# A change to a kernel

A Trainium2 kernel in raw Bass. Each change is traced through the code before it is run; then its result is given, and at the end why.

## The inputs

From the reference program:

~~~python
kernel_name = 'mk_xattn_seq_d1_seqx_r2_5eebc4'
~~~

The reference program's inputs, by name, type and shape:

~~~text
x: float32 [2, 2048, 512]
ctx_768: float32 [2, 77, 384]
mask_BxS2_if1: int32 [2, 77]
L0_xattn_Wq: float32 [512, 4096]
L0_xattn_Wk: float32 [384, 4096]
L0_xattn_Wv: float32 [384, 4096]
L0_xattn_Wo: float32 [4096, 512]
L0_xattn_gamma: float32 [512]
L0_xattn_beta: float32 [512]
~~~

## The kernel

This version passes the check below. Parts that the changes do not touch are left out, as marked.

~~~python
from contextlib import ExitStack
import concourse.bass as bass
from concourse import mybir
F32 = mybir.dt.float32
F32R = mybir.dt.float32r
I32 = mybir.dt.int32
ALU = mybir.AluOpType
ACT = mybir.ActivationFunctionType
AX_X = mybir.AxisListType.X
P = 128
BANK = 512
EPS = 1e-5
# ... lines 13 to 15 left out
class Shapes:
    def __init__(self, x_tiles, ctx_t, w_proj, w_out, mask):
# ... lines 18 to 21 left out
        self.toks = ctx_t.shape[2]
        self.batches, self.keys = mask.shape
        self.heads = w_proj.shape[0]
        self.dim = w_proj.shape[2] * P
        self.dim_t = self.dim // P
        self.row = self.heads * self.keys
        self.half = self.row // 2
        self.key_t = -(-self.row // P)
        self.per_batch = self.tiles // self.batches
        assert self.toks == self.batches * self.keys and self.half <= BANK and self.heads % 2 == 0
        assert 2 * self.toks <= BANK and self.model <= BANK and self.dim_t == self.model_t == 4
        assert self.batches == 2
    def key_rows(self, j):
        return min(P, self.row - j * P)
def transposes_during(s):
    plan, j = [], 0
    for h in range(s.heads + 1):
        ready = []
        while j < s.key_t and j * P + s.key_rows(j) <= s.keys * h:
            ready += [(j, b) for b in range(s.batches)]
# ... lines 42 to 44 left out
def build(nc, x_tiles, x_rows, ctx_t, wk, wq_t, wv, wo, mask, gamma, beta, out):
    s = Shapes(x_tiles, ctx_t, wk, wo, mask)
    T, H, USES = s.tiles, s.heads, 2 * s.heads
    W_RING, XT_RING, X_RING, OUT_RING = 3, 2, 3, 3
    CHUNK = 2
# ... lines 50 to 56 stand in the diff
    T1, T2, T4, T3 = range(4)
# ... lines 58 to 64 stand in the diff
    groups = [g for part in plan for g in part]
    group_no = {g: n for n, g in enumerate(groups)}
    with ExitStack() as stack:
        def sb(name, shape, dt=F32):
            return stack.enter_context(nc.sbuf_tensor(name, shape, dt))
        def sem(name):
            return stack.enter_context(nc.semaphore(name))
        ctx_sb = sb("ctx_sb", [P, s.ctx_t, s.toks])
        with ExitStack() as split:
            ctx_split = split.enter_context(nc.sbuf_tensor("ctx_split", [P, s.ctx_t, 2 * s.toks], F32R))
        t_lo1 = sb("t_lo1", [P, 3, KT, s.half], F32R)
# ... lines 76 to 78 left out
        mask_sb = sb("mask_sb", [P, s.toks], I32)
        mask_low = sb("mask_low", [P, s.toks])
# ... lines 81 to 84 left out
        with ExitStack() as late:
            def lt(name, shape, dt=F32):
                return late.enter_context(nc.sbuf_tensor(name, shape, dt))
            xo_lo0 = lt("xo_lo0", [P, 7, KT, P], F32R)
            x_sum = lt("x_sum", [P, 4, KT, P])
            xo_hi0 = lt("xo_hi0", [P, 7, KT, P], F32R)
            xo_lo1 = lt("xo_lo1", [P, 7, KT, P], F32R)
            lt("gap0", [P, 256])
            xo_hi1 = lt("xo_hi1", [P, 7, KT, P], F32R)
            lt("gap1", [P, 256])
            mask_bias = lt("mask_bias", [P, s.batches, s.half])
# ... lines 96 to 98 left out
        with ExitStack() as raw:
            w_proj_sb = [raw.enter_context(nc.sbuf_tensor(f"w_proj{n}", [P, s.dim_t, s.ctx_t, P], F32))
                         for n in range(W_RING)]
            w_out_sb = [raw.enter_context(nc.sbuf_tensor(f"w_out{n}", [P, s.model_t, s.dim_t, P], F32))
                        for n in range(W_RING)]
        w_proj_lo = [sb(f"w_proj_lo{n}", [P, s.dim_t, s.ctx_t, P], F32R) for n in range(W_RING)]
        w_out_lo = [sb(f"w_out_lo{n}", [P, s.model_t, s.dim_t, P], F32R) for n in range(W_RING)]
        with ExitStack() as values:
            v_t0 = values.enter_context(nc.sbuf_tensor("v_t0", [P, s.dim_t, s.toks], F32))
            values.enter_context(nc.sbuf_tensor("gap6", [P, s.dim_t, s.toks], F32))
            v_t = [v_t0, values.enter_context(nc.sbuf_tensor("v_t1", [P, s.dim_t, s.toks], F32))]
        kv_t = [sb(f"kv_t{n}", [P, s.dim_t, 2 * s.toks], F32R) for n in range(2)]
        with ExitStack() as spare:
# ... lines 112 to 129 stand in the diff
        sb("gap2", [P, 288])
        prob1 = sb("prob1", [P, s.row])
        neg_max = [sb(f"neg_max{n}", [P, H]) for n in range(2)]
        sums = [sb(f"sums{n}", [P, H]) for n in range(2)]
        inv_sums = sb("inv_sums", [P, H])
# ... lines 135 to 138 left out
        with nc.sbuf_tensor("w_out_hi0", [P, s.model_t, s.dim_t, P], F32R) as w_out_hi0, \
                nc.sbuf_tensor("vw_t", [P, s.model_t, s.batches, s.row], F32) as vw_t:
            w_out_hi = [w_out_hi0, w_out_hi1]
        c2 = sb("c2", [P, s.row])
        u2_w2 = sb("u2_w2", [P, 2, s.half])
        u2, w2 = u2_w2[:, 0, :], u2_w2[:, 1, :]
# ... lines 145 to 151 stand in the diff
        centred = [sb(f"centred{n}", [P, s.model]) for n in range(2)]
        out_sb = [sb(f"out_sb{n}", [P, s.model]) for n in range(OUT_RING)]
        var_eps = [var_eps0, sb("var_eps1", [P, 1])]
        rstd = [rstd0, sb("rstd1", [P, 1])]
        stats_last = sb("stats_last", [P, 2, 6])
        pairs = [stack.enter_context(nc.psum_tensor(f"pair{n}", [P, 2, 512], F32)) for n in range(4)]
# ... lines 158 to 164 left out
        ps_proj = pairs[0:2]
        ps_outp = pairs[2:4]
        def ps_vw(h, b):
            return (ps_proj[1] if h < H - 1 else ps_proj[0] if h < H else ps_outp[1])[:, b, :]
        ld_ctx, ld_mask, ld_gamma, ld_beta = sem("ld_ctx"), sem("ld_mask"), sem("ld_gamma"), sem("ld_beta")
        ld_first = [sem(f"ld_first{n}") for n in range(s.dim_t)]
        ld_second = [sem(f"ld_second{n}") for n in range(s.dim_t)]
        ld_third = [sem(f"ld_third{n}") for n in range(2)]
        ld_w_proj = [sem(f"ld_w_proj{n}") for n in range(W_RING)]
        ld_w_out = [sem(f"ld_w_out{n}") for n in range(W_RING)]
        ld_xt = [sem(f"ld_xt{n}") for n in range(XT_RING)]
        ld_x = [sem(f"ld_x{n}") for n in range(X_RING)]
        stored = [sem(f"stored{n}") for n in range(OUT_RING)]
        stored_last = sem("stored_last")
        pe_proj, pe_outp, pe_vw = sem("pe_proj"), sem("pe_outp"), sem("pe_vw")
        pe_pt, pe_out = sem("pe_pt"), sem("pe_out")
        pe_last, pe_prod = sem("pe_last"), sem("pe_prod")
        act_ctx_hi, act_p_hi, act_o_hi = sem("act_ctx_hi"), sem("act_p_hi"), sem("act_o_hi")
        act_kv_hi, act_a_hi, act_vw_t, act_vw_hi = sem("act_kv_hi"), sem("act_a_hi"), sem("act_vw_t"), sem("act_vw_hi")
        act_exp, act_pt_hi = sem("act_exp"), sem("act_pt_hi")
        act_scaled, act_t_hi, act_xo_hi, act_s1 = sem("act_scaled"), sem("act_t_hi"), sem("act_xo_hi"), sem("act_s1")
        act_x = sem("act_x")
        act_exp_a, act_seed, pe_open = sem("act_exp_a"), sem("act_seed"), sem("pe_open")
        dve_mask, dve_ctx_lo, dve_o_lo = sem("dve_mask"), sem("dve_ctx_lo"), sem("dve_o_lo")
        dve_kv_lo, dve_rest = sem("dve_kv_lo"), sem("dve_rest")
        dve_a_lo, dve_vw_lo = sem("dve_a_lo"), sem("dve_vw_lo")
        dve_max, dve_inv, dve_prob = sem("dve_max"), sem("dve_inv"), sem("dve_prob")
# ... lines 192 to 202 stand in the diff
        def halves_of(t):
            return t.rearrange("p (a n) -> p a n", a=2)
        def use(n, ring):
            return DMA_INC * (n // ring + 1)
        def first(pair):
            return pair[:, :, 0:s.toks]
        def second(pair):
            return pair[:, :, s.toks:2 * s.toks]
        def by_batch(ap):
            return ap.rearrange("p m (b k) -> p m b k", b=s.batches)
# ... lines 213 to 216 left out
        def half_cols(w, half):
            return w[:, 2 * half:2 * half + 2, :, :]
        def block_of(chunk, tile, half):
            cols = slice(half * KT * P, (half + 1) * KT * P)
            return xt_in[chunk % XT_RING][:, tile, cols].rearrange("p (k q) -> p k q", q=P)
        def right(a, b, half, cols):
            return a[:, half * KT:(half + 1) * KT, b, cols * s.half:(cols + 1) * s.half]
        def t_at(t, a, n, b):
            return right(a, b, 0, 1) if n == T3 else t[b][:, n, :, :]
        def whole(u):
# ... lines 227 to 236 stand in the diff
            return kv_full[u] if u < FULL_OUT else v_t[u % 2][:, :, :]
        def nth_product(p, n):
            return PRODUCTS * p + n
        def s3_done(p):
            return nth_product(p, 5 if p < 2 else 4)
        def c11_done(p):
            return nth_product(p, 4 if p < 2 else 5)
        def use_w_out(u):
# ... lines 245 to 269 stand in the diff
        block = stack.enter_context(nc.Block())
        @block.sync
        def _(sp):
            xt_v = x_tiles.rearrange("t p k q -> p t (k q)")
            x_v = x_rows.rearrange("(t p) n -> p t n", p=P)
            def load_xt(c):
                if c < XT_RING:
                    sp.wait_ge(act_t_hi, len(T_PARTS))
                    sp.wait_ge(dve_t_lo, len(T_PARTS))
# ... lines 279 to 282 left out
                sp.dma_start(xt_in[c % XT_RING][:, :, :], xt_v[:, CHUNK * c:CHUNK * (c + 1), :])\
# ... lines 284 to 289 left out
            def load_w_proj(u):
                src = (wk, wv)[u // H][u % H]
                if u >= W_RING:
                    sp.wait_ge(pe_proj, 2 * (u - W_RING + 1))
                if u == 0:
                    for m in range(1, s.dim_t, 2):
                        sp.dma_start(tile_cols(w_proj_sb[0], m), tile_cols(src, m)).then_inc(ld_first[m], DMA_INC)
                elif u == 1:
                    for m in range(1, s.dim_t, 2):
                        sp.dma_start(tile_cols(w_proj_sb[1], m), tile_cols(src, m)).then_inc(ld_second[m], DMA_INC)
                else:
                    sp.dma_start(w_proj_sb[u % W_RING][:, :, :, :], src).then_inc(ld_w_proj[u % W_RING], DMA_INC)
            def load_w_out(u):
                src = (wq_t, wo)[u // H][u % H]
                if u >= W_RING:
                    sp.wait_ge(pe_outp, 2 * (u - W_RING + 1))
                if u == 0:
                    for half in range(2):
                        sp.dma_start(half_cols(w_out_sb[0], half), half_cols(src, half)).then_inc(ld_third[half], DMA_INC)
                else:
                    sp.dma_start(w_out_sb[u % W_RING][:, :, :, :], src).then_inc(ld_w_out[u % W_RING], DMA_INC)
            sp.dma_start(ctx_sb[:, :, :], ctx_t).then_inc(ld_ctx, DMA_INC)
            load_w_proj(0)
            for u in range(USES):
                if u + 1 < USES:
# ... lines 315 to 323 left out
            sp.wait_ge(pe_outp, 2 * USES)
            for c in range(X_RING):
                load_x(c)
            for i in range(T + OUT_RING):
# ... lines 328 to 336 left out
                elif t >= 0:
# ... lines 338 to 346 left out
        def _(pe):
            def short_product(pair, bank, w_hi, w_lo, moving, m, tiles):
                steps = [(w, n, k) for k in range(tiles) for w, n in ((w_hi, 2 * s.toks), (w_lo, s.toks))]
# ... lines 350 to 353 left out
                return mm
            def full_product(pair, bank, w, moving, m, tiles):
                for k in range(tiles):
                    mm = pe.matmul(pair[:, bank, 0:s.toks], w[:, m, k, :], moving[:, k, 0:s.toks],
# ... lines 358 to 366 stand in the diff
            def project_full(u):
                for m in range(s.dim_t):
                    half = m // 2
                    if u < 2:
                        pe.wait_ge((ld_first, ld_second)[u][m], DMA_INC)
                    elif m == 0:
                        pe.wait_ge(ld_w_proj[u % W_RING], use_w_proj(u))
                    if m % 2 == 0 and u > 0:
                        wait_kv(u - 1, half)
                    if m == 2 and u > H + 1:
                        pe.wait_ge(dve_vw_lo, sum(len(part) for part in plan[:u - 1 - H]))
                    mm = full_product(ps_proj[half], m % 2, w_proj_sb[u % W_RING], ctx_sb, m, s.ctx_t)
                    if m % 2:
                        mm.then_inc(pe_proj, 1)
            def project(u):
                for m in range(s.dim_t):
# ... lines 383 to 387 left out
                    mm = short_product(ps_proj[half], m % 2, w_proj_hi[u % 2], w_proj_lo[u % W_RING],
# ... lines 389 to 391 left out
            def wait_out(u, half):
                if u < H:
                    pe.wait_ge(dve_a_lo, 2 * u + half + 1)
                elif whole_out(u):
                    pe.wait_ge(act_vw_t, 2 * (u - H) + half + 1)
                else:
                    pe.wait_ge(dve_vw_sum, summed_before(u) + half + 1)
            def out_product_full(u):
                wait_kv(u, 1)
                for m in range(s.model_t):
# ... lines 402 to 404 left out
                    elif m == 0:
                        pe.wait_ge(ld_w_out[u % W_RING], use_w_out(u))
                    if u > 0 and m % 2 == 0:
                        wait_out(u - 1, half)
                    mm = full_product(ps_outp[half], m % 2, w_out_sb[u % W_RING], value_of(u), m, s.dim_t)
# ... lines 410 to 413 left out
                    if m == 1 and u == USES - 1:
                        open_bank_a()
            def out_product(u):
                wait_kv(u, 1)
                for m in range(s.model_t):
# ... lines 419 to 425 stand in the diff
                    if m % 2:
                        mm.then_inc(pe_outp, 1)
                    if m == 2 and u >= H:
                        transpose_vw(u - H)
            def transpose_vw(h):
                for j, b in plan[h]:
                    n, rows = group_no[j, b], s.key_rows(j)
                    pe.wait_ge(act_vw_t, 2 * h)
                    pe.wait_ge(dve_vw_sum, summed_before(H + h))
# ... lines 435 to 438 left out
                    elif h == H - 1:
                        wait_kv(USES - 1, 0)
# ... lines 441 to 444 left out
            def product(p, bank, left, right_hi, right_lo, begin=True):
                hi, lo = xo_hi[p % 2], xo_lo[p % 2]
                passes = [(hi, right_hi), (hi, right_lo), (lo, right_hi)]
                for k in range(KT):
                    for n, (xs, r) in enumerate(passes):
                        mm = pe.matmul(bank[:, 0:s.half], xs[:, left, k, :], r[:, k, :],
                                       start=(begin and k == 0 and n == 0),
                                       stop=(k == KT - 1 and n == len(passes) - 1),
                                       skip_group_check=not begin)
                mm.then_inc(pe_prod, 1)
            def open_bank_a():
                wait_kv(USES - 1, 1)
                pe.wait_ge(dve_vw_lo, sum(len(part) for part in plan[:H - 1]))
                pe.matmul(bank_a[:, 0:s.half], ones[:, 0:P], ones[:, 0:s.half], start=True, stop=True)\
                  .then_inc(pe_open, 1)
            def first_products(p):
                b = batch_of(p)
                if p == 0:
                    pe.wait_ge(act_t_hi, len(T_PARTS))
                    pe.wait_ge(dve_t_lo, len(T_PARTS))
# ... lines 465 to 467 left out
                product(p, bank_a, A11, right(a_hi, b, 0, 0), right(a_lo, b, 0, 0), False)
# ... lines 469 to 472 left out
                product(p, bank_b, S2, t_at(t_hi, a_hi, T2, b), t_at(t_lo, a_lo, T2, b))
                if p == 0:
                    transpose_vw(H)
                    pe.wait_ge(dve_vw_lo, sum(len(part) for part in plan[:H]))
                product(p, bank_d, S1, t_at(t_hi, a_hi, T1, b), t_at(t_lo, a_lo, T1, b))
            def product_on_a(p):
                b = batch_of(p)
                pe.wait_ge(act_s1, p + 1)
                product(p, bank_a, A12, right(a_hi, b, 1, 0), right(a_lo, b, 1, 0), False)
            def product_s3(p):
# ... lines 483 to 486 left out
                product(p, bank_b, S3, t_at(t_hi, a_hi, T3, b), t_at(t_lo, a_lo, T3, b))
# ... lines 488 to 503 left out
            def out_rows(i):
# ... lines 505 to 508 left out
                hi, lo = pt_hi[i % 2], pt_lo[i % 2]
# ... lines 510 to 516 left out
            def last_out_rows():
# ... lines 518 to 520 left out
                hi, lo = pt_hi[LAST % 2], pt_lo[LAST % 2]
# ... lines 522 to 574 left out
        def _(act):
            for w, ld, to in ((wk[0], ld_first, w_proj_sb[0]), (wk[1], ld_second, w_proj_sb[1])):
                for m in range(0, s.dim_t, 2):
                    act.dma_start(tile_cols(to, m), tile_cols(w, m)).then_inc(ld[m], DMA_INC)
            act.dma_start(mask_sb[:, :], mask.rearrange("b k -> (b k)").partition_broadcast(P)).then_inc(ld_mask, DMA_INC)
            def round_ctx():
                act.wait_ge(ld_ctx, DMA_INC)
                act.activation(ctx_split[:, :, 0:s.toks], ctx_sb[:, :, :], ACT.Copy).then_inc(act_ctx_hi, 1)
            def round_w_proj(u):
                act.wait_ge(ld_w_proj[u % W_RING], use_w_proj(u))
                if u >= FULL_PROJ + 2:
                    act.wait_ge(pe_proj, 2 * (u - 1))
                for half in range(2):
                    act.activation(half_cols(w_proj_hi[u % 2], half), half_cols(w_proj_sb[u % W_RING], half),
                                   ACT.Copy).then_inc(act_p_hi, 1)
            def round_w_out(u):
                act.wait_ge(ld_w_out[u % W_RING], use_w_out(u))
                if u > FULL_OUT:
                    act.wait_ge(pe_outp, 2 * (u - 1))
                for half in range(2):
                    act.activation(half_cols(w_out_hi[u % 2], half), half_cols(w_out_sb[u % W_RING], half),
                                   ACT.Copy).then_inc(act_o_hi, 1)
            def round_kv(u):
                if u >= 2:
                    act.wait_ge(pe_outp, 2 * (u - 1))
                to = value_of(u) if whole_out(u) else kv_t[u % 2]
                for half in range(2):
                    act.wait_ge(pe_proj, 2 * u + half + 1)
                    act.activation(to[:, 2 * half:2 * half + 2, 0:s.toks], first(ps_proj[half]),
                                   ACT.Copy, scale=kv_scale[u]).then_inc(act_kv_hi, 1)
            def take_out_product(u, half):
                act.wait_ge(pe_outp, 2 * u + half + 1)
                to, done = (a_hi, act_a_hi) if u < H else (vw_t, act_vw_t)
                act.activation(head_cols(to, half, u % H), by_batch(first(ps_outp[half])), ACT.Copy).then_inc(done, 1)
            def split_vw(h):
                for j, b in plan[h]:
                    rows = s.key_rows(j)
                    act.wait_ge(pe_vw, group_no[j, b] + 1)
                    if rows < P:
                        act.wait_ge(dve_pad, 2 * s.batches)
                    act.activation(vw_hi[0:rows, b, j, :], ps_vw(h, b)[0:rows, 0:s.model], ACT.Copy)\
                       .then_inc(act_vw_hi, 1)
            def seed(p):
                if p == 0:
                    act.wait_ge(pe_open, 1)
                    act.wait_ge(dve_rows, s.batches)
                else:
                    act.wait_ge(act_exp_a, p)
                act.activation(bank_a[:, 0:s.half], mask_bias[:, batch_of(p), :], ACT.Copy).then_inc(act_seed, 1)
# ... lines 624 to 637 left out
            def exps_second(p):
                i = 2 * p + 1
                act.wait_ge(dve_max, i + 1)
                for h in range(H):
                    cols = slice(h * s.keys, (h + 1) * s.keys)
                    e = act.activation(prob[i % 2][:, cols], c2[:, cols], ACT.Exp,
# ... lines 644 to 651 stand in the diff
                if p >= 2:
                    act.wait_ge(pe_prod, PRODUCTS * (p - 1))
                elif p == 1:
                    act.wait_ge(pe_outp, 2 * (USES - 2))
                else:
                    act.wait_ge(pe_proj, 2 * (USES - 1))
                act.activation(xo_hi[p % 2][:, A11:A12 + 1, :, :],
                               xt_in[c % XT_RING][:, 0, :].rearrange("p (b k q) -> p b k q", b=2, q=P),
                               ACT.Copy).then_inc(act_xo_hi, 1)
                act.activation(xo_hi[p % 2][:, A22, :, :], block_of(c, 1, 1), ACT.Copy).then_inc(act_xo_hi, 1)
            def round_sums(p):
                act.wait_ge(pool_sum, 4 * p + 2)
                act.activation(xo_hi[p % 2][:, S1:S2 + 1, :, :], x_sum[:, 0:2, :, :], ACT.Copy).then_inc(act_xo_hi, 1)
                act.wait_ge(pool_sum, 4 * p + 4)
                act.activation(xo_hi[p % 2][:, S3:S4 + 1, :, :], x_sum[:, 2:4, :, :], ACT.Copy).then_inc(act_xo_hi, 1)
            def copy_s1(p):
# ... lines 668 to 670 left out
                act.activation(s1[:, :], bank_a[:, 0:s.half], ACT.Copy).then_inc(act_s1, 1)
            def split_pt(i):
# ... lines 673 to 675 left out
                act.activation(pt_hi[i % 2][:, :, :], pt_blocks, ACT.Copy).then_inc(act_pt_hi, 1)
            def scale(i):
# ... lines 678 to 680 left out
                act.activation(c, c, ACT.Copy, scale=rstd[i % 2][:, 0:1]).then_inc(act_scaled, 1)
            def scale_first_half(i):
# ... lines 683 to 685 left out
                act.activation(c, c, ACT.Copy, scale=rstd[i % 2][:, 0:1]).then_inc(act_scaled, 1)
            def last_x():
# ... lines 688 to 691 left out
                act.activation(last_ab, halves_of(x_in[c % X_RING][:, LAST % CHUNK, :]), ACT.Copy).then_inc(act_x, 1)
            round_ctx()
            round_kv(0)
            for u in range(USES):
                if u + 1 < USES:
                    round_kv(u + 1)
# ... lines 698 to 709 stand in the diff
                    round_sums(0)
                elif u == USES - 1:
                    round_blocks(1)
                take_out_product(u, 0)
                if u == USES - 1:
# ... lines 715 to 724 stand in the diff
            split_vw(H)
            exps_first(0)
            copy_s1(1)
            exps_second(0)
# ... lines 729 to 759 left out
        def _(dve):
            for v in (vw_hi, vw_lo):
                for b in range(s.batches):
                    dve.memset(v[PAD_FROM:P, b, s.key_t - 1, :].bitcast(F32), 0.0).then_inc(dve_pad, 1)
            def split_ctx():
                dve.wait_ge(act_ctx_hi, 1)
                dve.tensor_tensor(ctx_split[:, :, s.toks:2 * s.toks], ctx_sb[:, :, :],
                                  ctx_split[:, :, 0:s.toks].bitcast(F32), ALU.subtract).then_inc(dve_ctx_lo, 1)
            def bias_of_mask():
                dve.wait_ge(ld_mask, DMA_INC)
                dve.tensor_scalar(mask_low[:, :], mask_sb[:, :], 0.0, HALF_LOWEST, ALU.is_equal, ALU.mult)\
# ... lines 771 to 776 stand in the diff
                       .then_inc(dve_o_lo, 1)
            rests = [0]
            def next_rest():
                rests[0] += 1
                return rest[rests[0] % 2]
            def split_kv(u):
                for half in range(2):
                    tiles = kv_t[u % 2][:, 2 * half:2 * half + 2, :]
                    dve.wait_ge(act_kv_hi, 2 * u + half + 1)
                    if whole(u):
                        dve.scalar_tensor_tensor(out=tiles[:, :, s.toks:2 * s.toks], in0=first(ps_proj[half]),
                                                 scalar=kv_scale[u], in1=tiles[:, :, 0:s.toks].bitcast(F32),
                                                 op0=ALU.mult, op1=ALU.subtract).then_inc(dve_kv_lo, 1)
                        continue
                    r = next_rest()
                    dve.scalar_tensor_tensor(out=r[:, :, :], in0=first(ps_proj[half]), scalar=kv_scale[u],
                                             in1=tiles[:, :, 0:s.toks].bitcast(F32), op0=ALU.mult,
                                             op1=ALU.subtract).then_inc(dve_rest, 1)
                    dve.wait_ge(dve_rest, rests[0])
# ... lines 796 to 806 stand in the diff
                    dve.wait_ge(act_a_hi, 2 * u + half + 1)
                    dve.tensor_tensor(head_cols(a_lo, half, u), by_batch(first(pair)),
                                      head_cols(a_hi, half, u).bitcast(F32), ALU.subtract).then_inc(dve_a_lo, 1)
                else:
                    r = by_batch(next_rest()[:, :, :])
                    dve.wait_ge(act_a_hi, 2 * u + half + 1)
                    dve.tensor_tensor(r, by_batch(first(pair)), head_cols(a_hi, half, u).bitcast(F32), ALU.subtract)\
                       .then_inc(dve_rest, 1)
                    dve.wait_ge(dve_rest, rests[0])
                    dve.tensor_tensor(head_cols(a_lo, half, u), by_batch(second(pair)), r, ALU.add)\
                       .then_inc(dve_a_lo, 1)
            def add_out_product(u, half):
                cols = head_cols(vw_t, half, u - H)
                dve.wait_ge(act_vw_t, 2 * (u - H) + half + 1)
                dve.tensor_tensor(cols, by_batch(second(ps_outp[half])), cols, ALU.add).then_inc(dve_vw_sum, 1)
            def split_vw(h, batches=range(s.batches)):
                for j, b in plan[h]:
                    if b not in batches:
                        continue
                    rows = s.key_rows(j)
                    dve.wait_ge(act_vw_hi, group_no[j, b] + 1)
                    if rows < P:
                        dve.wait_ge(dve_pad, 2 * s.batches)
                    dve.tensor_tensor(vw_lo[0:rows, b, j, :], ps_vw(h, b)[0:rows, 0:s.model],
                                      vw_hi[0:rows, b, j, :].bitcast(F32), ALU.subtract).then_inc(dve_vw_lo, 1)
            def bias_rows():
                dve.wait_ge(pe_outp, 2 * (USES - 1))
                dve.wait_ge(dve_mask, 1)
                for b in range(s.batches):
# ... lines 836 to 858 stand in the diff
                add_w2(p)
            def add_u2(p):
                dve.wait_ge(pe_prod, PRODUCTS * p + 2)
                dve.wait_ge(act_s1, p + 1)
                if p > 0:
                    dve.wait_ge(dve_comb, COMBINED * p)
                dve.tensor_tensor(u2, bank_b[:, 0:s.half], s1[:, :], ALU.add).then_inc(dve_comb, 1)
            def add_w2(p):
                dve.wait_ge(pe_prod, PRODUCTS * p + 3)
                dve.wait_ge(dve_comb, COMBINED * p + 1)
                dve.tensor_tensor(w2, bank_d[:, 0:s.half], u2, ALU.add).then_inc(dve_comb, 1)
            def combine_c22(p):
# ... lines 871 to 874 left out
                dve.tensor_tensor(c2[:, s.half:s.row], bank_b[:, 0:s.half], w2, ALU.add).then_inc(dve_comb, 1)
            def max_of(to, src, heads):
                return dve.tensor_reduce(to, src.rearrange("p (h k) -> p h k", h=heads), AX_X, ALU.max, negate=True)
# ... lines 878 to 883 left out
            def combine_c12(p):
                a = 2 * p
                dve.wait_ge(pe_prod, PRODUCTS * p + 6)
                dve.tensor_tensor(c12[:, :], bank_d[:, 0:s.half], w2, ALU.add).then_inc(dve_comb, 1)
                dve.wait_ge(dve_comb, COMBINED * p + 4)
                max_of(neg_max[a % 2][:, H // 2:H], c12[:, :], H // 2).then_inc(dve_max, 1)
            def combine_c21(p):
                a = 2 * p
                dve.wait_ge(pe_prod, PRODUCTS * p + 7)
                dve.tensor_tensor(c2[:, 0:s.half], bank_b[:, 0:s.half], u2, ALU.add).then_inc(dve_comb, 1)
# ... lines 894 to 906 left out
            def split_pt(i):
                dve.wait_ge(act_pt_hi, i + 1)
                dve.tensor_tensor(pt_lo[i % 2][:, :, :], pt_blocks, pt_hi[i % 2][:, :, :].bitcast(F32),
                                  ALU.subtract).then_inc(dve_pt_lo, 1)
            def residual(i):
# ... lines 912 to 918 left out
                dve.tensor_tensor(y, ps_out[:, i % 2, 0:s.model], x_in[c % X_RING][:, i % CHUNK, :], ALU.add)\
# ... lines 920 to 931 left out
            def add_eps(i):
# ... lines 933 to 936 left out
                dve.tensor_scalar(var_eps[i % 2][:, :], mv[:, 1:2], EPS, None, ALU.add).then_inc(dve_ve, 1)
            def centre(i, y):
# ... lines 939 to 941 left out
                dve.scalar_tensor_tensor(out=centred[i % 2][:, :], in0=y, scalar=mv[:, 0:1], in1=gamma_sb[:, :],
                                         op0=ALU.subtract, op1=ALU.mult).then_inc(dve_centred, 1)
            def finish(i, cols):
                last = i % OUT_RING
                dve.wait_ge(pool_rstd, i + 1)
                dve.wait_ge(dve_centred, i + 1)
                dve.wait_ge(stored[last], DMA_INC * (i // OUT_RING))
                dve.scalar_tensor_tensor(out=out_sb[last][:, cols], in0=centred[i % 2][:, cols],
                                         scalar=rstd[i % 2][:, 0:1], in1=beta_sb[:, cols], op0=ALU.mult,
                                         op1=ALU.add).then_inc(dve_last, 1)
# ... lines 952 to 954 left out
            def last_centre():
# ... lines 956 to 960 left out
                dve.scalar_tensor_tensor(out=halves_of(centred[LAST % 2][:, :]), in0=last_ab, scalar=mv[:, 0:1],
                                         in1=halves_of(gamma_sb[:, :]), op0=ALU.subtract, op1=ALU.mult)\
                   .then_inc(dve_centred, 1)
            split_ctx()
            bias_of_mask()
# ... lines 966 to 1010 stand in the diff
            max_c11(0)
            combine_c22(0)
            combine_c12(0)
            combine_c21(0)
# ... lines 1015 to 1065 left out
        def _(pool):
# ... lines 1067 to 1077 left out
            def shift(i):
# ... lines 1079 to 1081 left out
                pool.tensor_tensor(out_sb[i % OUT_RING][:, :], centred[i % 2][:, :], beta_sb[:, :], ALU.add)\
                    .then_inc(pool_out, 1)
            def shift_first_half(i):
                pool.wait_ge(act_scaled, i + 1)
                pool.wait_ge(stored[i % OUT_RING], DMA_INC * (i // OUT_RING))
                pool.tensor_tensor(out_sb[i % OUT_RING][:, 0:COLS], centred[i % 2][:, 0:COLS], beta_sb[:, 0:COLS],
                                   ALU.add).then_inc(pool_out, 1)
            def block_sums(p):
# ... lines 1090 to 1094 left out
                if p == 0:
                    pool.wait_ge(pe_proj, 2 * (USES - 2))
# ... lines 1097 to 1099 left out
                pool.tensor_tensor(sum1, a21, a22, ALU.add).then_inc(pool_sum, 1)
                pool.wait_ge(pool_sum, 4 * p + 1)
                pool.tensor_tensor(sum2, sum1, a11, ALU.subtract).then_inc(pool_sum, 1)
                pool.tensor_tensor(sum3, a11, a21, ALU.subtract).then_inc(pool_sum, 1)
                pool.wait_ge(pool_sum, 4 * p + 2)
                pool.tensor_tensor(sum4, a12, sum2, ALU.subtract).then_inc(pool_sum, 1)
            def split_block(p, block, count, rounded):
# ... lines 1107 to 1109 left out
                elif p == 1:
                    pool.wait_ge(pe_outp, 2 * USES)
                else:
                    pool.wait_ge(pe_proj, 2 * USES)
                pool.wait_ge(act_xo_hi, SPLITS * p + rounded)
                src = xt_in[c % XT_RING][:, 0, :].rearrange("p (b k q) -> p b k q", b=2, q=P) if count == 2 \
                    else block_of(c, 1, 1).unsqueeze(1)
                blocks = slice(block, block + count)
                pool.tensor_tensor(xo_lo[p % 2][:, blocks, :, :], src, xo_hi[p % 2][:, blocks, :, :].bitcast(F32),
                                   ALU.subtract).then_inc(pool_xo_lo, 1)
            def split_sums(p, block, rounded):
                pool.wait_ge(act_xo_hi, SPLITS * p + rounded)
# ... lines 1122 to 1133 stand in the diff
            split_sums(0, S3, 4)
            split_block(0, A22, 1, 2)
            pool.wait_ge(ld_beta, DMA_INC)
            for p in range(NPAIRS):
                a = 2 * p
# ... lines 1139 to 1154 left out
            for i in range(T - 4, T):
# ... lines 1156 to 1158 left out
                elif i < LAST:
                    shift_first_half(i)
def kernel(x, ctx_768, mask_BxS2_if1, L0_xattn_Wq, L0_xattn_Wk, L0_xattn_Wv, L0_xattn_Wo, L0_xattn_gamma,
# ... lines 1162 to 1165 left out
    batches, queries, model = x.shape
    _, keys, ctx_width = ctx_768.shape
# ... lines 1168 to 1176 left out
    arrays = {
        "x_tiles": x.reshape(batches * queries // P, P, model // P, P).transpose(0, 3, 2, 1),
        "x_rows": x.reshape(batches * queries, model),
        "ctx_t": ctx.reshape(batches * keys, ctx_width // P, P).transpose(2, 1, 0),
# ... lines 1181 to 1192 left out
    out = nc.dram_tensor("out", (batches * queries, model), F32, kind="ExternalOutput").ap()
    build(nc, out=out, **aps)
    result = run_bass_kernel_spmd(nc, [arrays], core_ids=[0])
    return result.results[0]["out"].reshape(batches, queries, model)
~~~

## The check

Each version is built for the chip and then run in the instruction-level simulator with its race detector on. The run must end, and the outputs must be finite and agree with the reference within bounds. A version can fail by a data race, a semaphore race, a deadlock, NaN or inf, wrong values, a read of memory that it has not written, or a refusal by the build. The simulator fills memory that was never written with NaN and refuses most reads of bytes that still belong to an earlier tile. The race detector takes semaphore waits and drains, with what follows from them, as order. Queue order serves between TensorE's matmuls and transposes, except in the row-tile case below; on another engine it does not order a compute instruction's write after an earlier compute instruction's read, whatever the distance. It also counts as data races, when nothing orders them, two engines on one PSUM bank and 32-partition quadrant, reads included; two matmuls from different row tiles of one tiling mode into one bank and quadrant; and two Pool instructions in which different Q7 cores both read or both write the same 16 partitions, the cores being counted from each operand's start partition. A wait on an engine's compute instruction covers its earlier compute instructions. Most reads of SBUF or PSUM bytes last written under another tensor's name are refused, padding included.

## Change 1, to the kernel above

~~~diff
--- before.py
+++ after.py
@@ -50,7 +50,8 @@
     CHUNKS = T // CHUNK
     WARM_UP = 8
     FULL_PROJ, FULL_OUT = 3, 2
-    SPLIT_VALUES = (H, *range(H + 4, USES - 1))
+    SPLIT_VALUES = range(H, USES - 1)
+    POOL_HALVES = ((H + 1, 0), (H + 1, 1), (H + 2, 0), (H + 2, 1), (H + 3, 1))
     FROM_FULL = H + 2
     NPAIRS = T // 2
     A11, A12, A22, S1, S2, S3, S4 = range(7)
@@ -58,7 +59,7 @@
     PRODUCTS, SPLITS, COMBINED = 7, 4, 5
     KT = s.model_t // 2
     T_STEPS = {T1: 3, T2: 5, T4: 7, T3: 10}
-    T_PARTS = [(n, b) for n in (T1, T2, T4, T3) for b in range(s.batches)]
+    T_PARTS = [(n, b) for b in range(s.batches) for n in (T1, T2, T4, T3)]
     t_no = {part: n + 1 for n, part in enumerate(T_PARTS)}
     assert CHUNK == 2 and s.per_batch % 2 == 0
     plan = transposes_during(s)
@@ -112,18 +113,24 @@
             t_tmp3 = spare.enter_context(nc.sbuf_tensor("t_tmp3", [P, KT, s.half], F32))
         rest = [sb(f"rest{n}", [P, 2, s.toks]) for n in range(2)]
         with ExitStack() as spare:
-            t_tmp4 = [spare.enter_context(nc.sbuf_tensor(f"t_tmp4_{b}", [P, KT, s.half], F32)) for b in range(s.batches)]
+            kv_full1 = spare.enter_context(nc.sbuf_tensor("kv_full1", [P, s.dim_t, s.toks], F32))
         w_out_hi1 = sb("w_out_hi1", [P, s.model_t, s.dim_t, P], F32R)
         a_hi = sb("a_hi", [P, s.model_t, s.batches, s.row], F32R)
         a_lo = sb("a_lo", [P, s.model_t, s.batches, s.row], F32R)
         vw_hi = sb("vw_hi", [P, s.batches, s.key_t, s.model], F32R)
         vw_lo = sb("vw_lo", [P, s.batches, s.key_t, s.model], F32R)
+        with ExitStack() as spare:
+            t_tmp_x = [spare.enter_context(nc.sbuf_tensor(f"t_tmp_x{b}", [P, KT, s.half], F32)) for b in range(s.batches)]
+            t_tmp_z0 = spare.enter_context(nc.sbuf_tensor("t_tmp_z0", [P, KT, s.half], F32))
         xt_in = [sb(f"xt_in{n}", [P, CHUNK, s.model]) for n in range(XT_RING)]
         with ExitStack() as early:
             w_proj_hi = [early.enter_context(nc.sbuf_tensor(f"w_proj_hi{n}", [P, s.dim_t, s.ctx_t, P], F32R))
                          for n in range(2)]
         t_hi0 = sb("t_hi0", [P, 3, KT, s.half], F32R)
         t_lo0 = sb("t_lo0", [P, 3, KT, s.half], F32R)
+        with ExitStack() as spare:
+            spare.enter_context(nc.sbuf_tensor("gap7", [P, T4, KT, s.half], F32))
+            t_tmp_z1 = spare.enter_context(nc.sbuf_tensor("t_tmp_z1", [P, KT, s.half], F32))
         t_hi1 = sb("t_hi1", [P, 3, KT, s.half], F32R)
         t_hi, t_lo = [t_hi0, t_hi1], [t_lo0, t_lo1]
         c12 = sb("c12", [P, s.half])
@@ -145,7 +152,7 @@
         prob = [sb("prob0", [P, s.row]), prob1]
         assert s.dim_t * s.toks == s.row
         kv_full = [prob1[:, :].rearrange("p (m k) -> p m k", m=s.dim_t),
-                   t_tmp4[0][:, :, :].rearrange("p a n -> p (a n)").rearrange("p (m k) -> p m k", m=s.dim_t)]
+                   kv_full1[:, :, :]]
         pt_hi = [sb(f"pt_hi{n}", [P, s.key_t, P], F32R) for n in range(2)]
         pt_lo = [sb(f"pt_lo{n}", [P, s.key_t, P], F32R) for n in range(2)]
         sb("gap5", [P, s.model])
@@ -192,11 +199,12 @@
         dve_pt_lo, dve_resid, dve_stats, dve_mv = sem("dve_pt_lo"), sem("dve_resid"), sem("dve_stats"), sem("dve_mv")
         dve_ve, dve_rows, dve_t, dve_t_lo = sem("dve_ve"), sem("dve_rows"), sem("dve_t"), sem("dve_t_lo")
         dve_comb, dve_half_max = sem("dve_comb"), sem("dve_half_max")
-        dve_vw_sum, dve_kv_sum = sem("dve_vw_sum"), sem("dve_kv_sum")
+        dve_vw_sum = sem("dve_vw_sum")
         dve_centred, dve_pad, dve_last = sem("dve_centred"), sem("dve_pad"), sem("dve_last")
         pool_const, pool_p_lo = sem("pool_const"), sem("pool_p_lo")
         pool_rstd, pool_out = sem("pool_rstd"), sem("pool_out")
         pool_sum, pool_xo_lo = sem("pool_sum"), sem("pool_xo_lo")
+        pool_o_lo, pool_t = sem("pool_o_lo"), sem("pool_t")
         LAST = T - 1
         COLS = s.model // 2
         last_ab = ps_scores[0][:, :, 0:COLS]
@@ -227,10 +235,11 @@
             return u < FULL_PROJ or u >= FROM_FULL
         def whole_out(u):
             return u < FULL_OUT or (u >= H and u not in SPLIT_VALUES)
-        def summed_kv(u):
-            return whole_out(u) and not whole(u)
         def split_before(u):
             return sum(not whole_out(v) for v in range(u))
+        def rests_before(u, half, by_pool):
+            return sum(((v, n) in POOL_HALVES) == by_pool for v in range(u + 1) if not whole_out(v)
+                       for n in range(2) if (v, n) < (u, half))
         def summed_before(u):
             return 2 * sum(not whole_out(v) for v in range(H, u))
         def value_of(u):
@@ -245,25 +254,25 @@
             return use(u - (W_RING if u % W_RING == 0 else 0), W_RING)
         def use_w_proj(u):
             return use(u - (W_RING if u % W_RING < 2 else 0), W_RING)
-        def row_of(t):
-            return t.rearrange("p a n -> p (a n)")[:, 0:s.row].rearrange("p (k n) -> p k n", k=KT)
-        t_tmp = [[row_of(xt_in[0][:, :, :]), prob1[:, :].rearrange("p (k n) -> p k n", k=KT), t_tmp4[0][:, :, :]],
-                 [row_of(xt_in[1][:, :, :]), t_tmp3[:, :, :], t_tmp4[1][:, :, :]]]
-        T_IN = {T1: 0, T2: 1, T4: 0, T3: 2}
+        t_tmp = [[t_tmp_x[0][:, :, :], prob1[:, :].rearrange("p (k n) -> p k n", k=KT), t_tmp_z0[:, :, :]],
+                 [t_tmp_x[1][:, :, :], t_tmp3[:, :, :], t_tmp_z1[:, :, :]]]
+        T3_IN = (2, 0)
+        def t_in(n, b):
+            return t_tmp[b][{T1: 0, T2: 1, T4: 0, T3: T3_IN[b]}[n]]
         def right_steps(b):
             x, y, z = t_tmp[b]
+            last = t_tmp[b][T3_IN[b]]
             hi = [[right(a_hi, b, half, cols).bitcast(F32) for cols in range(2)] for half in range(2)]
             lo = [[right(a_lo, b, half, cols).bitcast(F32) for cols in range(2)] for half in range(2)]
             return [(y, hi[0][1], hi[0][0], ALU.subtract), (z, y, lo[0][1], ALU.add), (x, z, lo[0][0], ALU.subtract),
                     (z, hi[1][1], x, ALU.subtract), (y, z, lo[1][1], ALU.add),
                     (z, hi[1][0], y, ALU.subtract), (x, z, lo[1][0], ALU.add),
-                    (z, hi[1][1], hi[0][1], ALU.subtract), (y, z, lo[1][1], ALU.add), (z, y, lo[0][1], ALU.subtract)]
+                    (last, hi[1][1], hi[0][1], ALU.subtract), (y, last, lo[1][1], ALU.add), (last, y, lo[0][1], ALU.subtract)]
         t_steps = [right_steps(b) for b in range(s.batches)]
         def steps_of(n):
             return range(T_STEPS[n - 1] if n else 0, T_STEPS[n])
-        def t_done(n, b):
-            ahead = [part for part in T_PARTS if t_no[part] <= t_no[n, b]]
-            return sum(len(steps_of(m)) for m, _ in ahead)
+        def t_done(n):
+            return T_STEPS[n]
         def batch_of(p):
             return 2 * p // s.per_batch
         kv_scale = [float(s.dim) ** -0.5] * H + [1.0] * H
@@ -358,9 +367,7 @@
                                    start=(k == 0), stop=(k == tiles - 1))
                 return mm
             def wait_kv(u, half):
-                if summed_kv(u):
-                    pe.wait_ge(dve_kv_sum, 2 * sum(summed_kv(v) for v in range(u)) + half + 1)
-                elif whole_out(u):
+                if whole_out(u):
                     pe.wait_ge(act_kv_hi, 2 * u + half + 1)
                 else:
                     pe.wait_ge(dve_kv_lo, 2 * split_before(u) + half + 1)
@@ -419,7 +426,10 @@
                     half = m // 2
                     if m % 2 == 0:
                         pe.wait_ge(act_o_hi, 2 * split_before(u) + half + 1)
-                        pe.wait_ge(dve_o_lo, 2 * split_before(u) + half + 1)
+                        if (u, half) in POOL_HALVES:
+                            pe.wait_ge(pool_o_lo, rests_before(u, half, True) + 1)
+                        else:
+                            pe.wait_ge(dve_o_lo, rests_before(u, half, False) + 1)
                         wait_out(u - 1, half)
                     mm = short_product(ps_outp[half], m % 2, w_out_hi[u % 2], w_out_lo[u % W_RING],
                                        kv_t[u % 2], m, s.dim_t)
@@ -644,8 +654,11 @@
                                        bias=neg_max[i % 2][:, h:h + 1], accum_out=sums[i % 2][:, h:h + 1])
                 e.then_inc(act_exp, 1)
             def round_t(n, b):
-                act.wait_ge(dve_t, t_done(n, b))
-                act.activation(t_at(t_hi, a_hi, n, b), t_tmp[b][T_IN[n]], ACT.Copy).then_inc(act_t_hi, 1)
+                if b == 0:
+                    act.wait_ge(dve_t, t_done(n))
+                else:
+                    act.wait_ge(pool_t, t_done(n))
+                act.activation(t_at(t_hi, a_hi, n, b), t_in(n, b), ACT.Copy).then_inc(act_t_hi, 1)
             def round_blocks(p):
                 c = p
                 act.wait_ge(ld_xt[c % XT_RING], use(c, XT_RING))
@@ -698,12 +711,15 @@
                 if u + 2 < USES and not whole(u + 2):
                     round_w_proj(u + 2)
                 if u == H + 1:
-                    for part in T_PARTS[:4]:
-                        round_t(*part)
+                    round_t(T1, 0)
                 elif u == H + 2:
-                    for part in T_PARTS[4:6]:
-                        round_t(*part)
+                    round_t(T4, 0)
                 elif u == H + 3:
+                    round_t(T3, 0)
+                    round_t(T1, 1)
+                elif u == H + 4:
+                    round_t(T4, 1)
+                elif u == H + 5:
                     round_t(T3, 1)
                 if u == USES - 2:
                     round_blocks(0)
@@ -715,10 +731,12 @@
                     seed(0)
                 if u >= H:
                     split_vw(u - H)
-                if u == H + 2:
-                    round_t(T3, 0)
                 if u + 1 < USES and not whole_out(u + 1):
                     round_w_out(u + 1)
+                if u == H + 1:
+                    round_t(T2, 0)
+                elif u == H + 3:
+                    round_t(T2, 1)
                 take_out_product(u, 1)
             copy_s1(0)
             round_sums(1)
@@ -771,6 +789,8 @@
                    .then_inc(dve_mask, 1)
             def split_w_out(u):
                 for half in range(2):
+                    if (u, half) in POOL_HALVES:
+                        continue
                     dve.wait_ge(act_o_hi, 2 * split_before(u) + half + 1)
                     dve.tensor_tensor(half_cols(w_out_lo[u % W_RING], half), half_cols(w_out_sb[u % W_RING], half),
                                       half_cols(w_out_hi[u % 2], half).bitcast(F32), ALU.subtract)\
@@ -796,11 +816,6 @@
                     dve.scalar_tensor_tensor(out=tiles[:, :, s.toks:2 * s.toks], in0=second(ps_proj[half]),
                                              scalar=kv_scale[u], in1=r[:, :, :], op0=ALU.mult, op1=ALU.add)\
                        .then_inc(dve_kv_lo, 1)
-            def add_kv(u):
-                for half in range(2):
-                    values = value_of(u)[:, 2 * half:2 * half + 2, :]
-                    dve.wait_ge(act_kv_hi, 2 * u + half + 1)
-                    dve.tensor_tensor(values, second(ps_proj[half]), values, ALU.add).then_inc(dve_kv_sum, 1)
             def take_out_product(u, half):
                 pair = ps_outp[half]
                 if u < FULL_OUT:
@@ -836,23 +851,21 @@
                     low = mask_low[:, b * s.keys:(b + 1) * s.keys].unsqueeze(1).to_broadcast([P, H // 2, s.keys])
                     dve.tensor_tensor(mask_bias[:, b, :].rearrange("p (h k) -> p h k", h=H // 2), low, low, ALU.add)\
                        .then_inc(dve_rows, 1)
-            def right_sum(n, b):
+            def right_sum(n):
                 if n == T1:
                     dve.wait_ge(dve_a_lo, 2 * H)
                 elif n in (T4, T3):
-                    before = (T1 if n == T4 else T2, b)
+                    before = (T1 if n == T4 else T2, 0)
                     dve.wait_ge(act_t_hi, t_no[before])
                     dve.wait_ge(dve_t_lo, t_no[before])
-                done = t_done(n, b) - len(steps_of(n))
                 for k in steps_of(n):
-                    to, x, y, op = t_steps[b][k]
-                    if done:
-                        dve.wait_ge(dve_t, done)
+                    to, x, y, op = t_steps[0][k]
+                    if k:
+                        dve.wait_ge(dve_t, k)
                     dve.tensor_tensor(to, x, y, op).then_inc(dve_t, 1)
-                    done += 1
             def split_t(n, b):
                 dve.wait_ge(act_t_hi, t_no[n, b])
-                dve.tensor_tensor(t_at(t_lo, a_lo, n, b), t_tmp[b][T_IN[n]],
+                dve.tensor_tensor(t_at(t_lo, a_lo, n, b), t_in(n, b),
                                   t_at(t_hi, a_hi, n, b).bitcast(F32), ALU.subtract).then_inc(dve_t_lo, 1)
             def combine_first(p):
                 add_u2(p)
@@ -966,45 +979,43 @@
             for u in range(USES):
                 if u + 1 < USES and not whole_out(u + 1):
                     split_kv(u + 1)
-                elif u + 1 < USES and summed_kv(u + 1):
-                    add_kv(u + 1)
-                if u == H:
-                    right_sum(T1, 0)
                 if u < H:
                     take_out_product(u, 0)
                     if not whole_out(u + 1):
                         split_w_out(u + 1)
                     take_out_product(u, 1)
                     continue
-                if u == H + 2:
-                    split_t(T2, 0)
-                    split_t(T2, 1)
-                    right_sum(T3, 0)
+                if u == H + 1:
+                    split_t(T1, 0)
+                    right_sum(T4)
+                elif u == H + 2:
+                    split_t(T4, 0)
+                elif u == H + 3:
+                    split_t(T3, 0)
+                    split_t(T1, 1)
+                elif u == H + 4:
+                    split_t(T4, 1)
+                elif u == H + 5:
+                    split_t(T3, 1)
                 if not whole_out(u):
                     add_out_product(u, 0)
+                if u == H:
+                    right_sum(T1)
+                elif u == H + 1:
+                    split_t(T2, 0)
                 if u == USES - 1:
                     bias_rows()
                 split_vw(u - H)
                 if u + 1 < USES and not whole_out(u + 1):
                     split_w_out(u + 1)
+                if u == H + 3:
+                    split_t(T2, 1)
                 if not whole_out(u):
                     add_out_product(u, 1)
                 if u == H:
-                    right_sum(T1, 1)
-                    right_sum(T2, 0)
-                    right_sum(T2, 1)
+                    right_sum(T2)
                 elif u == H + 1:
-                    split_t(T1, 0)
-                    split_t(T1, 1)
-                    right_sum(T4, 0)
-                    right_sum(T4, 1)
-                elif u == H + 2:
-                    split_t(T4, 0)
-                    split_t(T4, 1)
-                    right_sum(T3, 1)
-                elif u == H + 3:
-                    split_t(T3, 0)
-                    split_t(T3, 1)
+                    right_sum(T3)
             add_u2(0)
             split_vw(H, [0])
             add_w2(0)
@@ -1122,12 +1133,39 @@
                 blocks, at = slice(block, block + 2), block - S1
                 pool.tensor_tensor(xo_lo[p % 2][:, blocks, :, :], x_sum[:, at:at + 2, :, :],
                                    xo_hi[p % 2][:, blocks, :, :].bitcast(F32), ALU.subtract).then_inc(pool_xo_lo, 1)
+            def split_w_out(u):
+                for half in range(2):
+                    if (u, half) in POOL_HALVES:
+                        pool.wait_ge(act_o_hi, 2 * split_before(u) + half + 1)
+                        pool.tensor_tensor(half_cols(w_out_lo[u % W_RING], half), half_cols(w_out_sb[u % W_RING], half),
+                                           half_cols(w_out_hi[u % 2], half).bitcast(F32), ALU.subtract)\
+                            .then_inc(pool_o_lo, 1)
+            def right_sum(n):
+                if n == T1:
+                    pool.wait_ge(dve_a_lo, 2 * H)
+                    pool.wait_ge(dve_kv_lo, 2 * split_before(FROM_FULL))
+                elif n in (T4, T3):
+                    before = (T1 if n == T4 else T4, 1)
+                    pool.wait_ge(act_t_hi, t_no[before])
+                    pool.wait_ge(dve_t_lo, t_no[before])
+                for k in steps_of(n):
+                    to, x, y, op = t_steps[1][k]
+                    if k:
+                        pool.wait_ge(pool_t, k)
+                    pool.tensor_tensor(to, x, y, op).then_inc(pool_t, 1)
             for u in range(FULL_PROJ, FROM_FULL):
                 for half in range(2):
                     pool.wait_ge(act_p_hi, 2 * (u - FULL_PROJ) + half + 1)
                     pool.tensor_tensor(half_cols(w_proj_lo[u % W_RING], half), half_cols(w_proj_sb[u % W_RING], half),
                                        half_cols(w_proj_hi[u % 2], half).bitcast(F32), ALU.subtract)\
                         .then_inc(pool_p_lo, 1)
+            split_w_out(H + 1)
+            split_w_out(H + 2)
+            right_sum(T1)
+            split_w_out(H + 3)
+            right_sum(T2)
+            right_sum(T4)
+            right_sum(T3)
             block_sums(0)
             split_block(0, A11, 2, 1)
             split_sums(0, S1, 3)
~~~

### Trace

1. The hunks in order.
- `SPLIT_VALUES` becomes H..USES-2; new `POOL_HALVES`; `T_PARTS` becomes batch-major.
- SBUF: `kv_full1` replaces `t_tmp4`; new aliases `t_tmp_x`, `t_tmp_z0` ahead of `xt_in`, `gap7` and `t_tmp_z1` ahead of `t_hi1`.
- `dve_kv_sum`, `summed_kv`, `add_kv` go; `pool_o_lo`, `pool_t`, `rests_before` come.
- `t_tmp`, `T3_IN`, `t_in`, `last`; `t_done(n)` is per batch.
- PE `out_product` waits on `pool_o_lo` or `dve_o_lo`.
- ACT `round_t` and DVE `split_t`/`right_sum` are reordered; DVE's `right_sum` does batch 0 only.
- Pool gains `split_w_out` and `right_sum` for batch 1.

2. Numbers. `s.dim_t * s.toks == s.row` gives 4·2·keys = H·keys, so H=8, USES=16, FROM_FULL=10. T1,T2,T4,T3 = 0,1,2,3. `t_no`: (T1,0)=1, (T2,0)=2, (T4,0)=3, (T3,0)=4, then 5..8 for batch 1. `whole_out` is now true for u=0,1,15. `split_before(u)`=u-2 for 2≤u≤15. With `whole(15)` true, `summed_kv` would be false everywhere, so the removed `dve_kv_sum` wait carries nothing.

3. Do the counts match issue order? ACT: u=9 (T1,0),(T2,0); u=10 (T4,0); u=11 (T3,0),(T1,1),(T2,1); u=12 (T4,1); u=13 (T3,1). That is 1..8 on `act_t_hi`. DVE `split_t`: u=9 T1,T2; u=10 T4; u=11 (T3,0),(T1,1),(T2,1); u=12; u=13: the same order on `dve_t_lo`. `dve_t` and `pool_t` each run 1..10, with step k waiting for k.

4. `w_out_lo` counts. Pool order (9,0),(9,1),(10,0),(10,1),(11,1); PE waits `pool_o_lo` 1,2,3,4,5. DVE halves before u=9: v=2..8, 14 of them; (11,0) waits `dve_o_lo`≥15, (12,0)≥16, (14,1)≥21, as DVE issues them.

5. Aliasing. A closed `spare` stack returns its bytes to the next allocation. One temp is KT·half = row fp32; `xt_in[n]` is 2·model = 1024 fp32 and row ≤ 1024, so `t_tmp_x0`, `x1`, `z0` lie from `xt_in0` on, and `z0` may run into `w_proj_hi0`, also the place of `t_hi0`. With three temps of row each and row ≤ 682 it would stay within `xt_in`. For keys=77, row=616 and 1848 ≤ 2048. Even at larger rows, `load_xt` waits for both T semaphores at 8. `gap7` has T4=2 slots, so `t_tmp_z1` is slot 2 of `t_hi1`, the (T4,1) destination.

6. Does `round_t(T4,1)` overwrite a live `z1`? It waits `pool_t`≥7; the last reader of `z1` is step 6 `(x, z, lo[1][0])`. T3 for batch 1 uses `last = t_tmp[1][0]`, so `z1` is finished. Pool's T3 writes x after waiting `t_no[(T4,1)]`=7 on both semaphores, and writes y after `dve_t_lo`≥7, which covers `split_t(T2,1)`. Closed.

7. `t_hi1` and `w_proj_hi`. `w_proj_hi` is 2·4·3·128 = 3072 fp32 under `t_hi0` and `t_lo0` (3·row each), so `z1`, from 3·row + 3·row + 2·row = 4928 on, does not sit on `w_proj_hi1`, read by `project(9)`. Pool's T1 waits `dve_kv_lo ≥ 2*split_before(10)`=16, the second half of `split_kv(9)`, which follows `act_kv_hi`≥20 and `pe_proj`≥20. That orders Pool's T1 after `project(9)`. `t_tmp3` precedes `rest`, so it aliases `rest0`; the last user of `rest` is `split_kv(9)` (u≥10 is `whole`), also covered by 16, and `take_out_product` by `dve_a_lo`≥16.

8. DVE batch 0. `right_sum(T1)` at u=8 writes y=`prob1`, z0, x0. `prob1` as `kv_full[0]` was read by PE at u=0, covered through `dve_a_lo`≥16. T4 at u=9 waits 1 on both, written just before. T3 waits 2; it writes z0, last read in step 6, covered by `dve_t`≥7. `round_t(T1,0)` writes `t_hi0` over `w_proj_hi0` after `round_kv(10)`, hence `pe_proj`≥22.

9. Deadlock on Pool? `split_w_out(9)` needs `act_o_hi` from `round_w_out(9)` at ACT u=8; `split_w_out(10)` needs ACT u=9, after `round_t(T1,0)`, which needs only DVE u=8. `round_t(T2,0)` needs `dve_t`≥5, at the end of DVE u=8. In DVE u=9, `split_t(T2,0)` follows `add_out_product(9,0)`, needing `take_out_product(9,0)`, issued before `round_t(T2,0)`. ACT u=11 `round_t(T3,0)` needs `right_sum(T3)` at the end of DVE u=9, free. `round_t(T1,1)` needs `pool_t`≥3, after `split_w_out(10)`. `split_w_out(11)` needs ACT u=10. `round_t(T2,1)` needs only Pool T2. Pool T4 needs `dve_t_lo`≥5, DVE u=11; ACT u=12 waits for it, and DVE u=11 up to there needs ACT u=11 only. Pool T3 needs DVE u=12's first line; ACT u=13 follows. `split_t(T2,1)` at DVE u=11 follows `split_w_out(12)`, fed by ACT u=11. PE `out_product(11)` needs Pool (11,1) only. No cycle.

10. Writes of `w_out_lo[u%3]` after PE's read at u-3: `round_w_out(u)` waits `pe_outp ≥ 2(u-1)`, carried by `act_o_hi`. Does the reload of `w_out_sb` wait for Pool's read? `load_w_out` waits `pe_outp ≥ 2(u-2)`, and that product waited on `pool_o_lo`. `round_w_out(u+2)` overwrites `w_out_hi[u%2]` after `pe_outp ≥ 2(u+1)`, likewise covered.

11. In-place alias in Pool `split_w_out`. `w_out_sb` lies under `w_out_lo` through `raw`, slot for slot by equal sizes, so the op reads under `w_out_sb` what the DMA wrote under that name, and writes the half ACT already read (`act_o_hi`). All Pool operands are SBUF starting at partition 0, so each Q7 core keeps its own 16 partitions. The `F32R` output on Pool already occurs for `w_proj_lo`, with the same operand form.

12. `v_t` against `kv_t`. `value_of(15)`=`v_t[1]` lies at offset 2·4·toks, the start of `kv_t1`; `round_kv(15)` waits `pe_outp`≥28, after `out_product(13)`. DVE's last access to `kv_t1`, `split_kv(13)`, precedes that product. `kv_full1` aliases `w_out_hi1`, first written by `round_w_out(3)` after `pe_outp`≥4.

13. `split_t(T3,b)` writes `a_hi`/`a_lo` block (0,1), read by step 9 `lo[0][1]` and step 7 `hi[0][1]`; `round_t(T3,b)` waits count 10 on the batch's semaphore, and `split_t` follows through `act_t_hi`. Closed.

14. PSUM in the newly split u=9,10,11. `add_out_product` waits `act_vw_t`; `wait_out` uses `summed_before`, now 2(u-8). `split_kv(u)` reads `ps_proj[1]`, which `transpose_vw` writes; its waits at lines 435 to 438 are left out. `wait_kv(u,1)` at the head of `out_product(u)` precedes the transpose at m==2 and covers `split_kv(u)`; for u+1 the PE order in lines 522 to 574 is left out.

15. `round_blocks(0)` at ACT u=14 needs `ld_xt`, needing `dve_t_lo`≥8 (DVE u=13 head) and the SP line `wait_ge(pe_outp, 2 * USES)` placement; where `load_xt` is issued is in lines left out. `xo` aliasing of the weight rings: `xo_hi0` waits `pe_proj`≥30; Pool's `block_sums(0)` waits `pe_proj`≥28, past the last use of `w_proj` slot 1, on which `x_sum` lies.

16. Weighing. Counts agree on every new semaphore, no wait cycle appears, and each alias has an ordering wait in the printed lines. SBUF does not grow. The riskiest new access is Pool's write of `t_tmp3` over `rest0`, closed by `pool.wait_ge(dve_kv_lo, 2 * split_before(FROM_FULL))`. The remaining risk lies in aliases under unprinted allocations. The version is expected to pass.

Verdict before the run: it passes the check (chance of passing: 72 in 100).

### Result

The version passed the check. It also gave the right result on a Trainium2 chip.

## Why change 1 passed

A near version failed with a data race:

~~~text
RaceCondition: Single-core race (core 0)
WRITE(t_tmp_z1) without proper synchronization with prior op READ(t_hi0) which is DVE instruction #88, but this WRITE is only synchronized with DVE instructions through #82.
Prior Instruction I-4098 : DVE TensorTensor wait:S[act_t_hi]>=1 out=[dt.float32r@t_lo0_set:[[1848, 128], [1, 616]]] in=[dt.float32@t_tmp_x0_set:[[616, 128], [1, 616]], dt.float32@t_hi0_set:[[1848, 128], [1, 616]]] op=AluOpType.subtract  update:S[dve_t_lo]++1
[cut]
~~~

From that version to this one (the hunks that bear on the fault; 4 others are left out):

~~~diff
--- before.py
+++ after.py
@@ -122,5 +122,5 @@
         with ExitStack() as spare:
             t_tmp_x = [spare.enter_context(nc.sbuf_tensor(f"t_tmp_x{b}", [P, KT, s.half], F32)) for b in range(s.batches)]
-            t_tmp_z = [spare.enter_context(nc.sbuf_tensor(f"t_tmp_z{b}", [P, KT, s.half], F32)) for b in range(s.batches)]
+            t_tmp_z0 = spare.enter_context(nc.sbuf_tensor("t_tmp_z0", [P, KT, s.half], F32))
         xt_in = [sb(f"xt_in{n}", [P, CHUNK, s.model]) for n in range(XT_RING)]
         with ExitStack() as early:
@@ -129,4 +129,7 @@
         t_hi0 = sb("t_hi0", [P, 3, KT, s.half], F32R)
         t_lo0 = sb("t_lo0", [P, 3, KT, s.half], F32R)
+        with ExitStack() as spare:
+            spare.enter_context(nc.sbuf_tensor("gap7", [P, T4, KT, s.half], F32))
+            t_tmp_z1 = spare.enter_context(nc.sbuf_tensor("t_tmp_z1", [P, KT, s.half], F32))
         t_hi1 = sb("t_hi1", [P, 3, KT, s.half], F32R)
         t_hi, t_lo = [t_hi0, t_hi1], [t_lo0, t_lo1]
@@ -252,9 +255,12 @@
         def use_w_proj(u):
             return use(u - (W_RING if u % W_RING < 2 else 0), W_RING)
-        t_tmp = [[t_tmp_x[0][:, :, :], prob1[:, :].rearrange("p (k n) -> p k n", k=KT), t_tmp_z[0][:, :, :]],
-                 [t_tmp_x[1][:, :, :], t_tmp3[:, :, :], t_tmp_z[1][:, :, :]]]
-        T_IN = {T1: 0, T2: 1, T4: 0, T3: 2}
+        t_tmp = [[t_tmp_x[0][:, :, :], prob1[:, :].rearrange("p (k n) -> p k n", k=KT), t_tmp_z0[:, :, :]],
+                 [t_tmp_x[1][:, :, :], t_tmp3[:, :, :], t_tmp_z1[:, :, :]]]
+        T3_IN = (2, 0)
+        def t_in(n, b):
+            return t_tmp[b][{T1: 0, T2: 1, T4: 0, T3: T3_IN[b]}[n]]
         def right_steps(b):
             x, y, z = t_tmp[b]
+            last = t_tmp[b][T3_IN[b]]
             hi = [[right(a_hi, b, half, cols).bitcast(F32) for cols in range(2)] for half in range(2)]
             lo = [[right(a_lo, b, half, cols).bitcast(F32) for cols in range(2)] for half in range(2)]
@@ -262,5 +268,5 @@
                     (z, hi[1][1], x, ALU.subtract), (y, z, lo[1][1], ALU.add),
                     (z, hi[1][0], y, ALU.subtract), (x, z, lo[1][0], ALU.add),
-                    (z, hi[1][1], hi[0][1], ALU.subtract), (y, z, lo[1][1], ALU.add), (z, y, lo[0][1], ALU.subtract)]
+                    (last, hi[1][1], hi[0][1], ALU.subtract), (y, last, lo[1][1], ALU.add), (last, y, lo[0][1], ALU.subtract)]
         t_steps = [right_steps(b) for b in range(s.batches)]
         def steps_of(n):
@@ -653,5 +659,5 @@
                 else:
                     act.wait_ge(pool_t, t_done(n))
-                act.activation(t_at(t_hi, a_hi, n, b), t_tmp[b][T_IN[n]], ACT.Copy).then_inc(act_t_hi, 1)
+                act.activation(t_at(t_hi, a_hi, n, b), t_in(n, b), ACT.Copy).then_inc(act_t_hi, 1)
             def round_blocks(p):
                 c = p
@@ -860,5 +866,5 @@
             def split_t(n, b):
                 dve.wait_ge(act_t_hi, t_no[n, b])
-                dve.tensor_tensor(t_at(t_lo, a_lo, n, b), t_tmp[b][T_IN[n]],
+                dve.tensor_tensor(t_at(t_lo, a_lo, n, b), t_in(n, b),
                                   t_at(t_hi, a_hi, n, b).bitcast(F32), ALU.subtract).then_inc(dve_t_lo, 1)
             def combine_first(p):
@@ -1140,5 +1146,5 @@
                     pool.wait_ge(dve_kv_lo, 2 * split_before(FROM_FULL))
                 elif n in (T4, T3):
-                    before = (T1 if n == T4 else T2, 1)
+                    before = (T1 if n == T4 else T4, 1)
                     pool.wait_ge(act_t_hi, t_no[before])
                     pool.wait_ge(dve_t_lo, t_no[before])
~~~

The riskiest new write is Pool's into `t_tmp_z1`. A closed `spare` stack hands its bytes to the next allocations, so each alias here must be ordered by semaphore waits or drains, with what follows from them, against whatever shares its bytes; the rule comes from the check and the code.

In the near version four temps of 616 fp32 stood ahead of `xt_in`: 2464 against 2·2·512 = 2048. `t_tmp_z1` covered 1848 to 2464, 416 elements past `xt_in`, onto `w_proj_hi0` and so onto slot T1 of `t_hi0`. The message names this pair: `WRITE(t_tmp_z1)` against I-4098, the read of `t_hi0` in `split_t(T1, 0)`. The writer is cut from the message, likely Pool step 1, `(z, y, lo[0][1], ALU.add)`; besides its own `pool_t`, Pool's T1 waits only on `dve_a_lo` and `dve_kv_lo`.

Here three temps end at 1848, inside `xt_in`, and `load_xt` waits for both T semaphores at 8. `gap7` puts `t_tmp_z1` on slot T4 of `t_hi1`. `round_t(T4, 1)` overwrites it only after `pool_t` reaches 7, past the last use of z, because `T3_IN = (2, 0)` moves batch 1's T3 into `t_tmp_x[1]`. That temp still holds the T4 sum, so `before = (T1 if n == T4 else T4, 1)` makes Pool wait for both of its readers; the version without that line is not run.

The trace in hindsight. Steps 5 and 6 decided it; step 5 took keys=77, and the message's 616 confirms it. Step 5 is wrong in what it draws from "Even at larger rows, `load_xt` waits": that wait orders only the DMA, not an overrun onto `t_hi0`, the near version's race. Step 7 is right that `z1` does not sit on `w_proj_hi1`: `z1` covers 1848+1848+1232 = 4928 to 5544, and the second `w_proj_hi` of 4·3·128 = 1536 covers 1536 to 3072. Steps 7 and 16 name only `rest0` under `t_tmp3`; its 616 elements cover both `rest` tensors of 308, and the same waits order both. Step 9 is false in "DVE u=12's first line": `split_kv(13)` comes before `split_t(T4, 1)` there, and ACT feeds it at the head of u=12, so no cycle follows. Step 13 is false in that `split_t(T3, b)` writes only `a_lo`; `round_t(T3, b)` writes `a_hi`. Step 16 named the overlap of `t_tmp3` with `rest0`, not the placement off `t_hi0`, as riskiest. Steps 14 and 15 rested on left-out lines; the pass settles them for the checker.

To carry over. When scratch tensors alias later allocations through a closed stack, add up their offsets to see whether they run past the intended tensor, then find a wait or an explicit drain between each writer of the shared bytes and every other reader or writer of them, through the scratch or through the tensor actually underneath.
